# A change to a kernel

A Trainium2 kernel in raw Bass. Each change is traced through the code before it is run; then its result is given, and at the end why.

## The inputs

From the reference program:

~~~python
kernel_name = 'mk_vit_tower_cls_d2_tok_img768_r4_e0205b'
~~~

The reference program's inputs, by name, type and shape:

~~~text
x: float32 [16, 3, 128, 128]
cls_tok: float32 [1, 1, 192]
L0_tok_w_patch: float32 [768, 192]
L0_tok_b_patch: float32 [192]
L0_tok_g1: float32 [192]
L0_tok_beta1: float32 [192]
L0_tok_w_qkv: float32 [192, 2304]
L0_tok_w_out: float32 [768, 192]
L0_tok_b_out: float32 [192]
L0_tok_g2: float32 [192]
L0_tok_beta2: float32 [192]
L0_tok_w_ff1: float32 [192, 768]
L0_tok_b_ff1: float32 [768]
L0_tok_w_ff2: float32 [768, 192]
L0_tok_b_ff2: float32 [192]
L0_attn_W_attn: float32 [192, 576]
L0_attn_b_attn: float32 [576]
L0_ffn_gumbel_weights: float32 [3]
L0_ffn_n1l_g: float32 [192]
L0_ffn_n1l_b: float32 [192]
L0_ffn_n1s_g: float32 [192]
L0_ffn_n1s_b: float32 [192]
L0_ffn_w_qkv: float32 [192, 576]
L0_ffn_w_proj: float32 [192, 192]
L0_ffn_b_proj: float32 [192]
L0_ffn_n2l_g: float32 [192]
L0_ffn_n2l_b: float32 [192]
L0_ffn_n2s_g: float32 [192]
L0_ffn_n2s_b: float32 [192]
L0_ffn_w_fc1: float32 [192, 768]
L0_ffn_b_fc1: float32 [768]
L0_ffn_w_fc2: float32 [768, 192]
L0_ffn_b_fc2: float32 [192]
L1_attn_x_r: float32 [6, 192]
L1_attn_x_w: float32 [6, 192]
L1_attn_x_k: float32 [6, 192]
L1_attn_x_v: float32 [6, 192]
L1_attn_x_a: float32 [6, 192]
L1_attn_x_g: float32 [6, 192]
L1_attn_w0: float32 [6, 192]
L1_attn_w1: float32 [6, 192, 64]
L1_attn_w2: float32 [6, 64, 192]
L1_attn_a0: float32 [6, 192]
L1_attn_a1: float32 [6, 192, 64]
L1_attn_a2: float32 [6, 64, 192]
L1_attn_v0: float32 [6, 192]
L1_attn_v1: float32 [6, 192, 32]
L1_attn_v2: float32 [6, 32, 192]
L1_attn_g1: float32 [6, 192, 128]
L1_attn_g2: float32 [6, 128, 192]
L1_attn_k_k: float32 [6, 192]
L1_attn_k_a: float32 [6, 192]
L1_attn_r_k: float32 [6, 3, 64]
L1_attn_W_r: float32 [6, 192, 192]
L1_attn_W_k: float32 [6, 192, 192]
L1_attn_W_v: float32 [6, 192, 192]
L1_attn_W_o: float32 [6, 192, 192]
L1_attn_ln_x_w: float32 [6, 192]
L1_attn_ln_x_b: float32 [6, 192]
L1_attn_ln1_w: float32 [6, 192]
L1_attn_ln1_b: float32 [6, 192]
L1_attn_ln2_w: float32 [6, 192]
L1_attn_ln2_b: float32 [6, 192]
L1_attn_c_x_k: float32 [6, 192]
L1_attn_W_ck: float32 [6, 192, 768]
L1_attn_W_cv: float32 [6, 768, 192]
L1_ffn_router_w: float32 [16, 192]
L1_ffn_router_b: float32 [16]
L1_ffn_corr_bias: float32 [16]
L1_ffn_gWg: float32 [16, 192, 96]
L1_ffn_gbg: float32 [16, 96]
L1_ffn_gWu: float32 [16, 192, 96]
L1_ffn_gbu: float32 [16, 96]
L1_ffn_gWd: float32 [16, 96, 192]
L1_ffn_gbd: float32 [16, 192]
L1_ffn_sWg: float32 [192, 192]
L1_ffn_sbg: float32 [192]
L1_ffn_sWu: float32 [192, 192]
L1_ffn_sbu: float32 [192]
L1_ffn_sWd: float32 [192, 192]
L1_ffn_sbd: float32 [192]
~~~

## The kernel

This version passes the check below. Parts that the changes do not touch are left out, as marked.

~~~python
from contextlib import ExitStack
D = 192
B = 16
HALVES = 2
S = 2
NB = B // HALVES // S
NTOK = 64
T = NTOK + 1
CT = NB * NTOK
C = NB * T
NH = 12
LAYERS = 6
# ... lines 13 to 19 left out
    assert len(set(names)) == len(names) <= len(pool)
    return dict(zip(names, pool)), range(pool[0].num, pool[0].num + len(names))
# ... lines 22 to 28 stand in the diff
    return ap.broadcast_to([*ap.shape[:axis], n, *ap.shape[axis + 1:]])
def by_batch(ap):
    return ap.rearrange("p a (b t) -> p a b t", b=NB)
def build(nc, dram, stop=99):
# ... lines 33 to 39 left out
    with outer:
        def sbuf(ctx, name, *shape):
            return ctx.enter_context(nc.sbuf_tensor(name, [128, *shape], F32))
        def field(buf, fields, name):
            at = 0
            for n, shape in fields:
                size = 1
                for k in shape:
                    size *= k
                if n == name:
                    part = buf[:, at:at + size]
                    if len(shape) == 2:
                        part = part.rearrange("p (a b) -> p a b", a=shape[0])
                    if len(shape) == 3:
                        part = part.rearrange("p (a b c) -> p a b c", a=shape[0], b=shape[1])
                    return part
                at += size
            raise KeyError(name)
        pool = [outer.enter_context(nc.semaphore(f"signal{n}")) for n in range(MAX_SIGNALS)]
        assert [p.num - pool[0].num for p in pool] == list(range(MAX_SIGNALS))
        psum = outer.enter_context(nc.psum_tensor("psum", [128, 8, 512], F32))
# ... lines 61 to 66 stand in the diff
        def stream(buf):
            return lambda s: buf[:, :, s]
# ... lines 69 to 79 stand in the diff
                dve.tensor_tensor(xc(s), x(s), spread(stat(s), 1, 2), ALU.subtract).then_inc(sm[p + "_centred"], 1)
            for s in range(S):
                dve.wait_ge(sm[p + "_rstd"], s + 1)
                dve.wait_ge(sm[p + "_centred"], S)
                dve.tensor_tensor(xn(s), xc(s), spread(rstd(s), 1, 2), ALU.mult).then_inc(sm[p + "_scaled"], 1)
        def norm_scalar(act, sm, p, xc, sq, stat, rstd, e=0):
            for s in range(S):
                act.wait_ge(sm[p + "_centred"], s + 1)
                act.activation(sq(s), xc(s), ACT.Square).then_inc(sm[p + "_squared"], 1)
            act.preload_act_table_set("natural_log_exp_and_others")
            for s in range(S):
                act.wait_ge(sm[p + "_var"], s + 1)
                act.activation(rstd(s), stat(s), ACT.Ln, bias=eps[:, e:e + 1]).then_inc(sm[p + "_log"], 1)
                act.wait_ge(sm[p + "_log"], s + 1)
                act.activation(rstd(s), rstd(s), ACT.Exp, scale=-0.5).then_inc(sm[p + "_rstd"], 1)
        def affine_scalar(act, sm, p, xn, out, gain, shift):
            for s in range(S):
                act.wait_ge(sm[p + "_scaled"], s + 1)
                for m in range(2):
                    last = act.activation(out(s)[:, m], xn(s)[:, m], ACT.Identity,
# ... lines 100 to 104 left out
        with ExitStack() as ctx:
            sm, used = semaphores(pool, "consts_in cleared")
            with nc.Block() as block:
                @block.sync
                def _(sp):
                    sp.dma_start(consts[:, :], dram["consts"][:, :]).then_inc(sm["consts_in"], 16)
# ... lines 111 to 119 left out
        with ExitStack() as ctx:
            wt = sbuf(ctx, "tok_weights", width(TOK_FIELDS))
            def w(name):
                return field(wt, TOK_FIELDS, name)
# ... lines 124 to 129 left out
            sq = sbuf(ctx, "tok_squared", 2, S, CT)
            rstd = sbuf(ctx, "tok_rstd", S, CT)
            hn = sbuf(ctx, "hn", 2, S, CT)
# ... lines 133 to 146 left out
            def stat(s):
                return psum[:, 4 + s, 0:CT]
# ... lines 149 to 152 left out
            with nc.Block() as block:
# ... lines 154 to 161 left out
                def _(pe):
# ... lines 163 to 170 left out
                    norm_tensor(pe, sm, "n1", stream(t), stream(sq), stat)
                    pe.wait_ge(sm["w_attn"], 16)
                    for s in range(S):
                        pe.wait_ge(sm["n1_affine"], s + 1)
                        for g in range(6):
                            if s:
                                pe.wait_ge(sm["q_copied" if g < 3 else "k_copied"], g % 3 + 1)
                            for e in range(2):
                                m = 2 * g + e
                                last = project(pe, [psum[:, g, CT * e:CT * e + CT]], w("w_qk")[:, :, 128 * m:128 * m + 128], hn[:, :, s])
                            last.then_inc(sm["qk_made"], 1)
                    for b in range(S * NB):
                        if b >= 2:
                            pe.wait_ge(sm["v_copied"], b - 1)
                        s, c = b // NB, b % NB * NTOK
                        for e in range(2):
# ... lines 187 to 193 stand in the diff
                        pe.wait_ge(sm["k_copied"], 3 * (p // 2 + 1) if p >= 2 else 6)
                        if p >= 2:
# ... lines 196 to 254 left out
                def _(dve):
# ... lines 256 to 261 left out
                    for b in range(S * NB):
                        dve.wait_ge(sm["v_made"], b + 1)
# ... lines 264 to 344 left out
        with ExitStack() as ctx:
            wt = sbuf(ctx, "relu_weights", width(RELU_FIELDS))
            def w(name):
                return field(wt, RELU_FIELDS, name)
            xc = sbuf(ctx, "relu_centred", 2, S, C)
            sq = sbuf(ctx, "relu_squared", 2, S, C)
# ... lines 351 to 356 left out
            xn = xc
            sm, used = semaphores(pool, "w_in " + norm_sems("n1") + "qk_made q_copied k_copied v_made v_copied "
                                  "scores_made att_ready o_made o_copied turned h_new")
            def stat(s):
                return psum[:, 6 + s, 0:C]
            def scores(n):
                return psum[0:T, 4 * (n % 2):4 * (n % 2) + 4, 0:3 * T]
            with nc.Block() as block:
# ... lines 365 to 368 left out
                def _(pe):
                    norm_tensor(pe, sm, "n1", stream(H), stream(sq), stat)
                    pe.wait_ge(sm["w_in"], 16)
                    for s in range(S):
                        pe.wait_ge(sm["n1_scaled"], s + 1)
                        for m in range(6):
                            if s:
                                pe.wait_ge(sm["q_copied" if m < 3 else "k_copied"], m % 3 + 1)
                            project(pe, [psum[:, m, 0:C]], w("w_qk")[:, :, 128 * m:128 * m + 128], xn[:, :, s]).then_inc(sm["qk_made"], 1)
                    pe.wait_ge(sm["n1_rstd"], S)
                    for n in range(S * NB):
                        if n >= 2:
                            pe.wait_ge(sm["v_copied"], n - 1)
# ... lines 382 to 388 stand in the diff
                            pe.wait_ge(sm["k_copied"], 3 * S)
                            pe.wait_ge(sm["v_copied"], S * NB)
# ... lines 391 to 400 left out
                    for n in range(S * NB):
# ... lines 402 to 410 left out
                        pe.transpose(psum[0:64, 4 * (n % 2) + 1, 384:384 + T], o[0:T, n % 2, 128:D], ident[0:T, 0:T]).then_inc(sm["turned"], 1)
                @block.vector
                def _(dve):
# ... lines 414 to 419 left out
                    for n in range(S * NB):
                        dve.wait_ge(sm["v_made"], n + 1)
                        dve.tensor_tensor(vt[0:T, n], psum[0:T, 6 + n % 2, 0:D], w("b_v")[0:T], ALU.add).then_inc(sm["v_copied"], 1)
# ... lines 423 to 438 left out
                def _(act):
# ... lines 440 to 445 left out
                    for n in range(S * NB):
# ... lines 447 to 449 left out
                        act.activation(o[0:T, n % 2], psum[0:T, 4 * (n % 2), 256:256 + D], ACT.Copy).then_inc(sm["o_copied"], 1)
            nc.all_engine_barrier(sems_to_clear=used)
        KEEP = (192, 96, 64)
        with ExitStack() as ctx:
            wt = sbuf(ctx, "ffn_weights", width(FFN_FIELDS))
            own = sbuf(ctx, "ffn_own", width(OWN_FIELDS))
            def w(name):
                return field(wt, FFN_FIELDS, name)
# ... lines 458 to 466 left out
            sq = sbuf(ctx, "ffn_squared", 2, S, C)
            hn = sbuf(ctx, "ffn_hn", 2, S, C)
# ... lines 469 to 476 left out
            of = sbuf(ctx, "ffn_of", 2, S, C)
# ... lines 478 to 483 left out
            N = S * NB
            def stat(s):
                return psum[:, 6 + s, 0:C]
# ... lines 487 to 489 left out
            with nc.Block() as block:
# ... lines 491 to 495 left out
                def _(gps):
                    gps.memset(w_fc2s[:, :, :, :], 0.0).then_inc(sm["merging"], 1)
                    gps.wait_ge(sm["w_in"], 32)
                    gps.wait_ge(sm["merging"], 1)
                    step = [1]
                    def link(ins):
                        step[0] += 1
                        ins.then_inc(sm["merging"], 1)
                        gps.wait_ge(sm["merging"], step[0])
                    link(gps.tensor_scalar(w_proj[:, :, :], w("w_proj"), coef[:, 0:1], None, ALU.mult))
                    link(gps.tensor_scalar(b_proj[:, :], w("b_proj"), coef[:, 0:1], None, ALU.mult))
                    link(gps.tensor_scalar(b_fc2[:, :], w("b_fc2"), coef[:, 0:1], None, ALU.mult))
                    link(gps.tensor_scalar(w_fc2[:, :, :], w("w_fc2"), coef[:, 0:1], None, ALU.mult))
                    for i in (1, 2):
                        n = KEEP[i]
                        c = coef[0:n, i:i + 1]
                        for out, whole in ((w_proj[0:n, 0, 0:n], w("w_proj")[0:n, 0, 0:n]), (b_proj[0:n, 0:1], w("b_proj")[0:n, 0:1]),
                                           (b_fc2[0:n, 0:1], w("b_fc2")[0:n, 0:1])):
                            part = merge[0:n, 0:out.shape[1]]
                            link(gps.tensor_scalar(part, whole, c, None, ALU.mult))
                            link(gps.tensor_tensor(out, out, part, ALU.add))
                        link(gps.tensor_scalar(w_fc2s[:, i - 1, :, 0:n], w("w_fc2")[:, :, 0:n], coef[:, i:i + 1], None, ALU.mult))
                    gps.memset(merge[:, 0:1], 0.0).then_inc(sm["merged"], 1)
                @block.tensor
                def _(pe):
                    norm_tensor(pe, sm, "n1", stream(H), stream(sq), stat)
                    pe.wait_ge(sm["n1_scaled"], S)
                    norm_tensor(pe, sm, "n2", stream(z), stream(sq), stat)
                    pe.wait_ge(sm["w_in"], 32)
                    for s in range(S):
                        pe.wait_ge(sm["n2_affine"], s + 1)
                        for m in range(6):
                            if s:
                                pe.wait_ge(sm["q_copied" if m < 3 else "k_copied"], m % 3 + 1)
                            project(pe, [psum[:, m, 0:C]], w("w_qk")[:, :, 128 * m:128 * m + 128], hn[:, :, s]).then_inc(sm["qk_made"], 1)
                    for n in range(N):
                        if n >= 2:
                            pe.wait_ge(sm["v_copied"], n - 1)
# ... lines 534 to 540 stand in the diff
                            pe.wait_ge(sm["k_copied"], 3 * S)
                            pe.wait_ge(sm["v_copied"], N)
# ... lines 543 to 552 left out
                    for n in range(N):
                        i, bank = n % 2, 4 * (n % 2)
# ... lines 555 to 557 left out
                        for h in range(NH):
                            last = pe.transpose(psum[0:T, bank + h // 6, T * (h % 6):T * (h % 6) + T],
# ... lines 560 to 569 left out
                        pe.transpose(psum[0:64, bank + 3, 128:128 + T], o[0:T, i, 128:D], ident[0:T, 0:T]).then_inc(sm["turned"], 1)
                    pe.wait_ge(sm["merged"], 1)
                    pe.wait_ge(sm["of_copied"], N)
                    for s in range(S):
                        project(pe, [psum[:, 2 * s + m, 0:C] for m in range(2)], w_proj, of[:, :, s]).then_inc(sm["projected"], 1)
# ... lines 575 to 601 left out
                def _(dve):
# ... lines 603 to 609 left out
                    for n in range(N):
                        dve.wait_ge(sm["v_made"], n + 1)
                        dve.tensor_copy(vt[0:T, n], psum[0:T, 6 + n % 2, 0:D]).then_inc(sm["v_copied"], 1)
# ... lines 613 to 656 left out
                def _(act):
# ... lines 658 to 669 left out
                    for n in range(N):
                        i, bank = n % 2, 4 * (n % 2)
# ... lines 672 to 677 left out
                        act.activation(probsT[0:T, i], psum[0:T, bank:bank + 2, 0:6 * T], ACT.Copy).then_inc(sm["probsT_copied"], 1)
                        act.wait_ge(sm["turned"], n + 1)
                        act.activation(of[:, 0, s, c:c + T], psum[:, bank + 3, 0:T], ACT.Copy)
                        act.activation(of[0:64, 1, s, c:c + T], psum[0:64, bank + 3, 128:128 + T], ACT.Copy).then_inc(sm["of_copied"], 1)
# ... lines 682 to 690 left out
        with ExitStack() as rwkv:
            x = sbuf(rwkv, "x", 2, S, C)
            vf = sbuf(rwkv, "v_first", 2, S, C)
            xn = sbuf(rwkv, "xn", 2, S, NB, T + 1)
# ... lines 695 to 697 left out
            sq = sbuf(rwkv, "squared", 2, S, C)
            rstd = sbuf(rwkv, "rstd", 2, S, C)
            xx = sbuf(rwkv, "xx", 2, S, C)
            mixed = [sbuf(rwkv, "x" + n, 2, S, C) for n in "rkvwag"]
            r, k, v, kf, gate, thw, tha, thv, kk, kb = [sbuf(rwkv, n, 2, S, C) for n in
                ("r", "k_raw", "v", "k_final", "gate", "tanh_w", "tanh_a", "tanh_v", "kk", "kk_a")]
            low = sbuf(rwkv, "low_rank", 4, S, C)
# ... lines 705 to 710 left out
            gram = sbuf(rwkv, "gram", S, 6, 2, 2, 64)
# ... lines 712 to 715 left out
            temp = sq
            def we(name):
                return field(early, EARLY_FIELDS, name)
            def wl(name):
                return field(late, LATE_FIELDS, name)
            def ve(name):
                return we("vec")[:, EARLY_VECS.index(name)]
            def vl(name):
                return wl("vec")[:, LATE_VECS.index(name)]
            def const(name):
                return field(consts, CONST_FIELDS, name)
            DENSE = [*(f"C hid{m}" for m in range(6)), *("A " + n for n in "r k v w1 a1 v1 g1 w2 a2 v2 g2".split())]
            def stat(s):
                return psum[:, 6 + s, 0:C]
            def tokens(s):
                return xn[:, :, s, :, 1:]
            with ExitStack() as ctx:
                sm, used = semaphores(pool, norm_sems("n0"))
# ... lines 734 to 740 stand in the diff
                        norm_tensor(pe, sm, "n0", stream(H), stream(sq), stat)
                    @block.vector
                    def _(dve):
                        norm_vector(dve, sm, "n0", stream(H), stream(xc), stat, lambda s: rstd[:, 0, s], stream(x))
                    @block.scalar
                    def _(act):
                        norm_scalar(act, sm, "n0", stream(xc), stream(sq), stat, lambda s: rstd[:, 0, s])
                nc.all_engine_barrier(sems_to_clear=used)
            A_STEPS = ["A mean", "A var", "A scale", "A shift", "A mix", "A r", "A k", "A v", "A w1", "A a1", "A v1", "A g1",
                       "A w2", "A a2", "A v2", "A g2", "A kk", "A rk", "A rkr", "A ab"]
            B_STEPS = ["B turn", "B gram", "B nv", *(f"B {part}{lv}" for lv in range(1, 6) for part in "wx"), "B u", "B y"]
# ... lines 752 to 761 left out
            def rwkv_block(steps, early_row, late_row):
# ... lines 763 to 776 left out
                def signal(name, s):
                    return sm[f"{name}_{s}"], 1
# ... lines 779 to 787 left out
                def bank(s, n):
                    return psum[:, 4 * s + n, 0:C]
# ... lines 790 to 793 left out
                with nc.Block() as block:
# ... lines 795 to 810 left out
                    def _(gps):
                        wait = waits(gps)
                        for step, s in steps:
                            if step == "A mean" and s == 0:
                                gps.wait_ge(sm["early_in"], 16)
                                gps.tensor_scalar(derived[:, 0:4, :], we("vec")[:, 0:4], 0.5, None, ALU.mult).then_inc(sm["derived"], 1)
                                gps.wait_ge(sm["derived"], 1)
                                gps.tensor_scalar(derived[:, 4, :], derived[:, 3, :], -1.0, 1.0, ALU.mult, ALU.add).then_inc(sm["derived"], 1)
                            elif step == "A rkr":
                                wait("v_steps", s, 5)
                                for m in range(2):
                                    for j in range(2):
                                        last = gps.tensor_copy(vp[:, m, s, 1 - j:NB:2], by_batch(v[:, :, s])[:, m, j:NB:2, 0:64])
                                last.then_inc(*signal("v_packed", s))
# ... lines 825 to 846 stand in the diff
                                q0, u = 64 * j, 2 * h + bp
                                last = pe.matmul(psum[q0:q0 + 64, 4 * s + n, 64 * u:64 * u + 64], left(q0, u, j), right(q0, u, j),
                                                 start=True, stop=True)
                            last.then_inc(*signal(made, s))
                        for step, s in steps:
# ... lines 852 to 861 stand in the diff
                                    pe.wait_ge(sm["early_in"], 16)
                                whole(s, we("W_r"), mixed[0], 0, "rkv_made")
                            elif step == "A k":
                                wait("mix_steps", s, 5)
                                whole(s, we("W_k"), mixed[1], 2, "rkv_made")
                            elif step == "A v":
                                wait("mix_steps", s, 7)
                                wait("r_copied", s)
                                whole(s, we("W_v"), mixed[2], 0, "rkv_made")
# ... lines 871 to 881 left out
                                wait("mix_steps", s, 13)
                                inner(s, "g1", 5, 128, 1, "inner_made")
# ... lines 884 to 901 stand in the diff
                                head_sums(s, "heads", temp, 2, "head_sums")
                            elif step == "A rk":
# ... lines 904 to 910 left out
                            elif step == "B turn":
# ... lines 912 to 914 left out
                                for bp in range(2):
                                    for m, rows in enumerate((128, 64)):
                                        c = D * bp + 128 * m
                                        last = pe.transpose(psum[:, 4 * s + 3, c:c + rows],
                                                            vp[0:rows, m, s, 2 * bp:2 * bp + 2].rearrange("p b t -> p (b t)"), ident[0:rows, 0:rows])
# ... lines 920 to 950 left out
                            elif step == "B y":
                                wait("u_copied", s)
                                for h, bp, j, b in units():
                                    n, r0, c = 2 * h + bp, head_rows(h), 256 * (h // 2) + 64 * b
                                    last = pe.matmul(psum[r0:r0 + 64, 4 * s, c:c + 64], uv[:, s, j, n], gram[:, s, n, j, 1], start=True, stop=True)
# ... lines 956 to 960 left out
                            elif step == "C var":
                                wait("gn_squared", s)
                                head_sums(s, "headavg", sq, 2, "gn_sums")
                            elif step == "C o":
                                if s == 0:
                                    pe.wait_ge(sm["late_in"], 16)
                                wait("gate_steps", s, 2)
# ... lines 968 to 977 stand in the diff
                                    wait("mix2_steps", s, 2)
                                if m >= 2:
                                    wait("relu_done", s, m - 1)
                                project(pe, [bank(s, 2 + m % 2)], wl("W_ck")[:, :, 128 * m:128 * m + 128], xx[:, :, s]).then_inc(*signal("hid_made", s))
                            elif step == "C out":
                                for i in range(6):
                                    wait("hid_ready", s, i + 1)
                                    for m in range(2):
                                        last = pe.matmul(bank(s, m), wl("W_cv")[:, i, 128 * m:128 * m + 128], hid[:, i, s],
# ... lines 987 to 989 left out
                    def _(dve):
                        wait = waits(dve)
                        for step, s in steps:
                            if step == "A mean":
                                wait("n1_sums", s)
                                dve.tensor_tensor(xc[:, :, s], x[:, :, s], spread(bank(s, 2), 1, 2), ALU.subtract).then_inc(*signal("n1_steps", s))
# ... lines 996 to 998 left out
                            elif step == "A shift":
                                wait("n1_affine", s)
                                dve.tensor_tensor(by_batch(xx[:, :, s]), xn[:, :, s, :, 0:T], tokens(s), ALU.subtract).then_inc(*signal("mix_steps", s))
# ... lines 1002 to 1010 left out
                            elif step == "A a1":
                                wait("inner_made", s, 2)
                                dve.tensor_copy(low[0:64, 1, s], psum[0:64, 4 * s + 3, 0:C]).then_inc(*signal("a1_copied", s))
                            elif step == "A v1":
                                wait("inner_made", s, 3)
                                dve.tensor_copy(low[0:32, 2, s], psum[0:32, 4 * s, 0:C]).then_inc(*signal("v1_copied", s))
                            elif step == "A g1":
                                wait("g1_tanh", s)
                                dve.tensor_scalar(low[:, 3, s], low[:, 3, s], 0.5, 0.5, ALU.mult, ALU.add).then_inc(*signal("g1_ready", s))
                            elif step == "A w2":
                                wait("outer_tanh", s)
                                dve.tensor_scalar(thw[:, :, s], thw[:, :, s], -RATE / 2, -RATE / 2, ALU.mult, ALU.add).then_inc(*signal("decay_steps", s))
# ... lines 1023 to 1033 left out
                            elif step == "A g2":
                                wait("outer_made", s, 4)
# ... lines 1036 to 1039 left out
                            elif step == "A rk":
                                wait("v_copied", s)
                                wait("outer_tanh", s, 3)
                                dve.tensor_tensor(xx[:, :, s], v[:, :, s], vf[:, :, s], ALU.subtract).then_inc(*signal("v_steps", s))
                                wait("v_steps", s, 1)
                                dve.scalar_tensor_tensor(vf[:, :, s], xx[:, :, s], we("first"), vf[:, :, s], ALU.mult, ALU.add).then_inc(*signal("v_steps", s))
                                wait("v_steps", s, 2)
                                dve.tensor_tensor(xx[:, :, s], vf[:, :, s], v[:, :, s], ALU.subtract).then_inc(*signal("v_steps", s))
                                wait("v_steps", s, 3)
                                dve.scalar_tensor_tensor(xx[:, :, s], thv[:, :, s], 1.0, xx[:, :, s], ALU.add, ALU.mult).then_inc(*signal("v_steps", s))
# ... lines 1050 to 1061 left out
                            elif step == "A ab":
                                wait("kk_ready", s)
                                wait("decays", s)
                                dve.scalar_tensor_tensor(kb[:, :, s], tha[:, :, s], 1.0, kk[:, :, s], ALU.add, ALU.mult).then_inc(*signal("a_ready", s))
# ... lines 1066 to 1073 left out
                            elif step == "B gram":
# ... lines 1075 to 1085 left out
                                dve.tensor_tensor(XT[:, s], XT[:, s], spread(const("eye"), 1, 6), ALU.add).then_inc(*signal("xt_ready", s))
                                wait("xt_ready", s)
                                dve.transpose(X_[:, s], XT[:, s]).then_inc(*signal("x_ready", s))
                            elif step[:3] == "B w":
                                lv = int(step[3])
                                wait("w_made", s, lv)
                                dve.tensor_tensor(W_[:, s], block_of(s, 0), spread(const("level")[:, lv], 1, 6), ALU.mult).then_inc(*signal("w_ready", s))
# ... lines 1093 to 1101 left out
                            elif step == "B y":
                                wait("y_made", s)
                                part = by_batch(y[:, :, s])[..., 1:T]
                                dve.tensor_tensor(part, part, psum[:, 4 * s, :].rearrange("p (m b t) -> p m b t", m=2, b=NB), ALU.add).then_inc(*signal("y_ready", s))
# ... lines 1106 to 1119 left out
                            elif step == "C n mean":
                                wait("n2_sums", s)
                                dve.tensor_tensor(xc[:, :, s], x[:, :, s], spread(bank(s, 2), 1, 2), ALU.subtract).then_inc(*signal("n2_steps", s))
# ... lines 1123 to 1125 left out
                            elif step == "C n shift":
                                wait("n2_affine", s)
                                dve.tensor_tensor(by_batch(xx[:, :, s]), xn[:, :, s, :, 0:T], tokens(s), ALU.subtract).then_inc(*signal("mix2_steps", s))
                                wait("mix2_steps", s)
                                for m in range(2):
                                    part = by_batch(xx[:, :, s])[:, m]
# ... lines 1132 to 1141 left out
                    def _(act):
                        wait = waits(act)
                        def inverse_root(s, p, src, out, e):
                            wait(p + "_sums", s, 2)
                            act.activation(out, src, ACT.Ln, bias=eps[:, e:e + 1]).then_inc(*signal(p + "_root", s))
                            wait(p + "_root", s)
                            act.activation(out, out, ACT.Exp, scale=-0.5).then_inc(*signal(p + "_root", s))
                        def squared(s, p):
                            wait(p + "_steps", s)
                            act.activation(sq[:, :, s], xc[:, :, s], ACT.Square).then_inc(*signal(p + "_squared", s))
# ... lines 1152 to 1157 left out
                        def half_tanh(s, i, n, out):
                            wait("outer_made", s, i + 1)
# ... lines 1160 to 1163 left out
                        for step, s in steps:
# ... lines 1165 to 1179 left out
                            elif step == "A w1":
                                wait("inner_made", s)
                                act.activation(low[0:64, 0, s], psum[0:64, 4 * s + 2, 0:C], ACT.Tanh).then_inc(*signal("w1_tanh", s))
                            elif step == "A g1":
                                wait("inner_made", s, 4)
                                act.activation(low[:, 3, s], bank(s, 1), ACT.Tanh, scale=0.5).then_inc(*signal("g1_tanh", s))
# ... lines 1186 to 1202 left out
                            elif step == "A kk":
# ... lines 1204 to 1210 left out
                                act.activation(rstd[:, :, s], rstd[:, :, s], ACT.Exp, scale=-0.5, bias=eps[:, 2:3]).then_inc(*signal("kk_root", s))
# ... lines 1212 to 1248 left out
                            elif step[:5] == "C hid":
                                m = int(step[5])
                                wait("hid_made", s, m + 1)
                                act.activation(hid[:, m, s], bank(s, 2 + m % 2), ACT.Relu).then_inc(*signal("relu_done", s))
# ... lines 1253 to 1265 left out
        with ExitStack() as moe:
            xn = sbuf(moe, "moe_xn", 2, S, C)
            cT = sbuf(moe, "weights_of_experts", S, C)
            experts = sbuf(moe, "experts", EXP_GROUP, width(EXPERT_FIELDS))
            with ExitStack() as ctx:
                wt = sbuf(ctx, "moe_weights", width(MOE_FIELDS))
                sq = sbuf(ctx, "moe_squared", 2, S, C)
                rstd = sbuf(ctx, "moe_rstd", S, C)
                N = S * NB
                score, choice = [sbuf(ctx, n, N, NEXP) for n in ("score", "choice")]
                high, low = [sbuf(ctx, n, N * 4, 2) for n in ("pair_max", "pair_min")]
# ... lines 1277 to 1281 left out
                hs = sbuf(ctx, "shared_hidden", 2, S, C)
                sm, used = semaphores(pool, "w_in experts_in " + norm_sems("n1") + "logits steps tanh_done chosen c_turned c_copied "
                                      "gate_made up_made silu_done hidden_ready out_made h_new")
                def w(name):
                    return field(wt, MOE_FIELDS, name)
                def stat(s):
                    return psum[:, 6 + s, 0:C]
                with nc.Block() as block:
# ... lines 1290 to 1296 left out
                    def _(pe):
                        norm_tensor(pe, sm, "n1", stream(H), stream(sq), stat)
                        pe.wait_ge(sm["w_in"], 16)
                        pe.wait_ge(sm["n1_scaled"], S)
                        for n in range(N):
# ... lines 1302 to 1308 stand in the diff
                            project(pe, [psum[:, 2 + 4 * s + m, 0:C] for m in range(2)], w("sWg"), xn[:, :, s]).then_inc(sm["gate_made"], 1)
                        for s in range(S):
                            if s == 0:
                                pe.wait_ge(sm["steps"], 1)
                            project(pe, [psum[:, 4 * s + m, 0:C] for m in range(2)], w("sWu"), xn[:, :, s]).then_inc(sm["up_made"], 1)
                        pe.wait_ge(sm["chosen"], 1)
                        pe.wait_ge(sm["silu_done"], S)
                        for n in range(N):
                            s, c = n // NB, n % NB * T
                            last = pe.transpose(psum[0:NEXP, 2 + 4 * s, c:c + T], choice[0:T, n], ident[0:T, 0:T])
                        last.then_inc(sm["c_turned"], 1)
                        for s in range(S):
                            pe.wait_ge(sm["hidden_ready"], s + 1)
                            pe.wait_ge(sm["c_copied"], S)
                            for m in range(2):
# ... lines 1324 to 1330 stand in the diff
                    def _(dve):
                        norm_vector(dve, sm, "n1", stream(H), stream(xn), stat, lambda s: rstd[:, s], stream(xn))
                        at = [0]
                        def link(ins):
                            at[0] += 1
                            ins.then_inc(sm["steps"], 1)
                            dve.wait_ge(sm["steps"], at[0])
# ... lines 1338 to 1340 left out
                        link(dve.tensor_tensor(score[P_], psum[P_, 0, 0:NEXP * N].rearrange("p (n e) -> p n e", n=N),
                                               spread(w("router_b")[P_], 1, N), ALU.add))
                        dve.wait_ge(sm["tanh_done"], 1)
                        link(dve.tensor_scalar(score[P_], score[P_], 0.5, 0.5, ALU.mult, ALU.add))
                        link(dve.tensor_tensor(choice[P_], score[P_], spread(w("corr")[P_], 1, N), ALU.add))
                        pairs = choice[P_].rearrange("p n (g a b) -> p (n g) a b", g=4, a=2)
                        dve.tensor_tensor(high[P_], pairs[:, :, :, 0], pairs[:, :, :, 1], ALU.max)
                        link(dve.tensor_tensor(low[P_], pairs[:, :, :, 0], pairs[:, :, :, 1], ALU.min))
# ... lines 1349 to 1401 left out
            with nc.Fori(0, NEXP // EXP_GROUP) as turn, ExitStack() as ctx:
# ... lines 1403 to 1406 left out
                def w(e, name):
                    return field(experts[:, e], EXPERT_FIELDS, name)
                with nc.Block() as block:
# ... lines 1410 to 1417 left out
                    def _(pe):
# ... lines 1419 to 1425 left out
                        for e in range(EXP_GROUP):
                            for s in range(S):
                                if e:
                                    pe.wait_ge(sm["hidden_ready"], S * (e - 1) + s + 1)
# ... lines 1430 to 1436 stand in the diff
                                pe.wait_ge(sm["silu_done"], S * e + s + 1)
                                pe.matmul(psum[0:NI, s, 0:C], w(e, "row")[0:NEXP], cT[0:NEXP, s], start=True, stop=True).then_inc(sm["c_spread"], 1)
# ... lines 1439 to 1468 left out
        with ExitStack() as ctx:
            sm, used = semaphores(pool, "stored")
            with nc.Block() as block:
                @block.sync
                def _(sp):
                    sp.dma_start(dram["out"][bass.ds(half, 1)].rearrange("a p n -> p (a n)"),
# ... lines 1475 to 1481 stand in the diff
TOK_FIELDS = [("w_patch", (6, PADM)), ("vec", (2, len(TOK_VECS))), ("b_ff1", (6,)),
              ("w_qk", (2, 1536)), ("w_v", (2, 768)),
# ... lines 1484 to 1486 left out
EARLY_FIELDS = [("vec", (len(EARLY_VECS), 2)), ("first", (1,)), ("W_r", (2, PADM)), ("W_k", (2, PADM)), ("W_v", (2, PADM)),
                ("w1", (2, 64)), ("a1", (2, 64)), ("v1", (2, 32)), ("g1", (2, 128)),
                ("w2", (PADM,)), ("a2", (PADM,)), ("v2", (PADM,)), ("g2", (PADM,))]
LATE_FIELDS = [("vec", (len(LATE_VECS), 2)), ("W_o", (2, PADM)), ("W_ck", (2, 768)), ("W_cv", (6, PADM))]
MOE_FIELDS = [("router", (2, NEXP)), ("router_b", (NEXP,)), ("corr", (NEXP,)), ("sWg", (2, PADM)), ("sWu", (2, PADM)),
              ("sWd", (2, PADM)), ("bias", (3, 2)), ("gbd", (PADM,))]
# ... lines 1493 to 1528 left out
def constants():
# ... lines 1530 to 1535 left out
    gram = np.block([[own, other], [other, own]])
    level = np.stack([((b // n) % 2 == 1) & (a // n == b // n - 1) for n in (1, 2, 4, 8, 16, 32)], axis=1)
    first = ((a % 2 == 1) & (b == a - 1))
    heads = (np.arange(128)[:, None] // 64 == np.arange(128)[None] // 64) * 1.0
# ... lines 1540 to 1546 stand in the diff
        "below16": every((np.arange(16)[None] < np.arange(16)[:, None]) * 1.0)})
def kernel(**inputs):
# ... lines 1549 to 1556 left out
    wv = tok["w_qkv"][:, 1536:].reshape(D, 6, 2, 64).transpose(0, 2, 1, 3).reshape(D, 768)
    arrays = {
        "patches": x, "consts": constants(), "cls": rows2(i["cls_tok"].reshape(D)),
        "tok": pack(TOK_FIELDS, {
            "w_patch": tiles(cols(tok["w_patch"])), "vec": rows2(np.stack([tok[n] for n in TOK_VECS], axis=-1)),
            "b_ff1": tiles(tok["b_ff1"]), "w_qk": rows2(tok["w_qkv"][:, :1536]), "w_v": rows2(wv),
# ... lines 1563 to 1624 left out
~~~

## The check

Each version is built for the chip and then run in the instruction-level simulator with its race detector on. The run must end, and the outputs must be finite and agree with the reference within bounds. A version can fail by a data race, a semaphore race, a deadlock, NaN or inf, wrong values, a read of memory that it has not written, or a refusal by the build. The simulator fills memory that was never written with NaN and refuses most reads of bytes that still belong to an earlier tile. The race detector takes semaphore waits and drains, with what follows from them, as order. Queue order serves between TensorE's matmuls and transposes, except in the row-tile case below; on another engine it does not order a compute instruction's write after an earlier compute instruction's read, whatever the distance. It also counts as data races, when nothing orders them, two engines on one PSUM bank and 32-partition quadrant, reads included; two matmuls from different row tiles of one tiling mode into one bank and quadrant; and two Pool instructions in which different Q7 cores both read or both write the same 16 partitions, the cores being counted from each operand's start partition. A wait on an engine's compute instruction covers its earlier compute instructions. Most reads of SBUF or PSUM bytes last written under another tensor's name are refused, padding included.

## Change 1, to the kernel above

~~~diff
--- before.py
+++ after.py
@@ -22,7 +22,7 @@
 def project(pe, outs, w, x):
     for m, out in enumerate(outs):
         pe.matmul(out, w[:, 0, 128 * m:128 * m + 128], x[:, 0], start=True, stop=False)
-        last = pe.matmul(out, w[0:64, 1, 128 * m:128 * m + 128], x[0:64, 1], start=False, stop=True)
+        last = pe.matmul(out, w[:, 1, 128 * m:128 * m + 128], x[:, 1], start=False, stop=True)
     return last
 def spread(ap, axis, n):
     ap = ap.unsqueeze(axis)
@@ -61,6 +61,7 @@
         flat = psum[:, :, :].rearrange("p a b -> p (a b)")
         consts = sbuf(outer, "consts", width(CONST_FIELDS))
         avg = field(consts, CONST_FIELDS, "avg")
+        avg1 = field(consts, CONST_FIELDS, "avg1")
         ident = field(consts, CONST_FIELDS, "ident")
         eps = field(consts, CONST_FIELDS, "eps")
         H = sbuf(outer, "H", 2, S, C)
@@ -69,11 +70,11 @@
         def norm_tensor(pe, sm, p, x, sq, stat):
             for s in range(S):
                 pe.matmul(stat(s), avg[:, :], x(s)[:, 0], start=True, stop=False)
-                pe.matmul(stat(s), avg[0:64, :], x(s)[0:64, 1], start=False, stop=True).then_inc(sm[p + "_mean"], 1)
+                pe.matmul(stat(s), avg1[:, :], x(s)[:, 1], start=False, stop=True).then_inc(sm[p + "_mean"], 1)
             for s in range(S):
                 pe.wait_ge(sm[p + "_squared"], s + 1)
                 pe.matmul(stat(s), avg[:, :], sq(s)[:, 0], start=True, stop=False)
-                pe.matmul(stat(s), avg[0:64, :], sq(s)[0:64, 1], start=False, stop=True).then_inc(sm[p + "_var"], 1)
+                pe.matmul(stat(s), avg1[:, :], sq(s)[:, 1], start=False, stop=True).then_inc(sm[p + "_var"], 1)
         def norm_vector(dve, sm, p, x, xc, stat, rstd, xn):
             for s in range(S):
                 dve.wait_ge(sm[p + "_mean"], s + 1)
@@ -187,7 +188,7 @@
                             out = psum[64 * e:64 * e + 64, 6 + b % 2, 0:384]
                             wv = w("w_v")[:, :, 384 * e:384 * e + 384]
                             pe.matmul(out, hn[:, 0, s, c:c + 64], wv[:, 0], start=True, stop=False)
-                            last = pe.matmul(out, hn[0:64, 1, s, c:c + 64], wv[0:64, 1], start=False, stop=True)
+                            last = pe.matmul(out, hn[:, 1, s, c:c + 64], wv[:, 1], start=False, stop=True)
                         last.then_inc(sm["v_made"], 1)
                     def make_scores(p):
                         pe.wait_ge(sm["q_copied"], 3 * (p // 2 + 1))
@@ -382,7 +383,7 @@
                         s, c = n // NB, n % NB * T
                         out = psum[0:T, 6 + n % 2, 0:D]
                         pe.matmul(out, xn[:, 0, s, c:c + T], w("w_v")[:, 0], start=True, stop=False)
-                        pe.matmul(out, xn[0:64, 1, s, c:c + T], w("w_v")[0:64, 1], start=False, stop=True).then_inc(sm["v_made"], 1)
+                        pe.matmul(out, xn[:, 1, s, c:c + T], w("w_v")[:, 1], start=False, stop=True).then_inc(sm["v_made"], 1)
                     def make_scores(n):
                         if n == 0:
                             pe.wait_ge(sm["q_copied"], 3 * S)
@@ -534,7 +535,7 @@
                         s, c = n // NB, n % NB * T
                         out = psum[0:T, 6 + n % 2, 0:D]
                         pe.matmul(out, hn[:, 0, s, c:c + T], w("w_v")[:, 0], start=True, stop=False)
-                        pe.matmul(out, hn[0:64, 1, s, c:c + T], w("w_v")[0:64, 1], start=False, stop=True).then_inc(sm["v_made"], 1)
+                        pe.matmul(out, hn[:, 1, s, c:c + T], w("w_v")[:, 1], start=False, stop=True).then_inc(sm["v_made"], 1)
                     def make_scores(n):
                         if n == 0:
                             pe.wait_ge(sm["q_copied"], 3 * S)
@@ -734,7 +735,7 @@
                 with nc.Block() as block:
                     @block.gpsimd
                     def _(gps):
-                        for part in (vf, xn, thw, tha, thv):
+                        for part in (vf, xn, thw, tha, thv, low):
                             gps.memset(part[:], 0.0)
                     @block.tensor
                     def _(pe):
@@ -825,22 +826,22 @@
                     @block.tensor
                     def _(pe):
                         wait = waits(pe)
-                        def sums(s, w, src, bank, made):
-                            pe.matmul(bank, w[:, :], src[:, 0, s], start=True, stop=False)
-                            pe.matmul(bank, w[0:64, :], src[0:64, 1, s], start=False, stop=True).then_inc(*signal(made, s))
+                        def sums(s, src, bank, made):
+                            pe.matmul(bank, avg[:, :], src[:, 0, s], start=True, stop=False)
+                            pe.matmul(bank, avg1[:, :], src[:, 1, s], start=False, stop=True).then_inc(*signal(made, s))
                         def head_sums(s, w, src, n, made):
-                            for m, rows in enumerate((128, 64)):
-                                last = pe.matmul(bank(s, n + m), const(w)[0:rows, :], src[0:rows, m, s], start=True, stop=True)
+                            for m in range(2):
+                                last = pe.matmul(bank(s, n + m), const(w)[:, :], src[:, m, s], start=True, stop=True)
                             last.then_inc(*signal(made, s))
                         def whole(s, w, src, n, made):
                             project(pe, [bank(s, n), bank(s, n + 1)], w, src[:, :, s]).then_inc(*signal(made, s))
                         def inner(s, w, i, rows, n, made):
                             out = psum[0:rows, 4 * s + n, 0:C]
                             pe.matmul(out, we(w)[:, 0], mixed[i][:, 0, s], start=True, stop=False)
-                            pe.matmul(out, we(w)[0:64, 1], mixed[i][0:64, 1, s], start=False, stop=True).then_inc(*signal(made, s))
-                        def widen(s, w, i, rows, n, made):
+                            pe.matmul(out, we(w)[:, 1], mixed[i][:, 1, s], start=False, stop=True).then_inc(*signal(made, s))
+                        def widen(s, w, i, n, made):
                             for m in range(2):
-                                last = pe.matmul(bank(s, n + m), we(w)[0:rows, 128 * m:128 * m + 128], low[0:rows, i, s], start=True, stop=True)
+                                last = pe.matmul(bank(s, n + m), we(w)[:, 128 * m:128 * m + 128], low[:, i, s], start=True, stop=True)
                             last.then_inc(*signal(made, s))
                         def square(s, n, left, right, made):
                             for h, bp, j, b in units():
@@ -852,10 +853,10 @@
                             if step == "A mean":
                                 if follows("A", "C", s):
                                     wait("x_new", s)
-                                sums(s, avg, x, bank(s, 2), "n1_sums")
+                                sums(s, x, bank(s, 2), "n1_sums")
                             elif step == "A var":
                                 wait("n1_squared", s)
-                                sums(s, avg, sq, bank(s, 2), "n1_sums")
+                                sums(s, sq, bank(s, 2), "n1_sums")
                             elif step == "A r":
                                 wait("mix_steps", s, 3)
                                 if s == 0:
@@ -884,18 +885,18 @@
                             elif step == "A w2":
                                 wait("w1_tanh", s)
                                 wait("a1_copied", s)
-                                widen(s, "w2", 0, 64, 2, "outer_made")
+                                widen(s, "w2", 0, 2, "outer_made")
                             elif step == "A a2":
                                 wait("v1_copied", s)
                                 wait("g1_tanh", s)
-                                widen(s, "a2", 1, 64, 0, "outer_made")
+                                widen(s, "a2", 1, 0, "outer_made")
                             elif step == "A v2":
                                 wait("outer_tanh", s)
-                                widen(s, "v2", 2, 32, 2, "outer_made")
+                                widen(s, "v2", 2, 2, "outer_made")
                             elif step == "A g2":
                                 wait("g1_ready", s)
                                 wait("outer_tanh", s, 2)
-                                widen(s, "g2", 3, 128, 0, "outer_made")
+                                widen(s, "g2", 3, 0, "outer_made")
                             elif step == "A kk":
                                 wait("k_squared", s)
                                 wait("outer_tanh", s, 3)
@@ -968,10 +969,10 @@
                                 whole(s, wl("W_o"), y, 0, "o_made")
                             elif step == "C n mean":
                                 wait("x_att", s)
-                                sums(s, avg, x, bank(s, 2), "n2_sums")
+                                sums(s, x, bank(s, 2), "n2_sums")
                             elif step == "C n var":
                                 wait("n2_squared", s)
-                                sums(s, avg, sq, bank(s, 2), "n2_sums")
+                                sums(s, sq, bank(s, 2), "n2_sums")
                             elif step[:5] == "C hid":
                                 m = int(step[5])
                                 if m == 0:
@@ -1302,7 +1303,7 @@
                             s, c = n // NB, n % NB * T
                             out = psum[0:T, 0, NEXP * n:NEXP * n + NEXP]
                             pe.matmul(out, xn[:, 0, s, c:c + T], w("router")[:, 0], start=True, stop=False)
-                            last = pe.matmul(out, xn[0:64, 1, s, c:c + T], w("router")[0:64, 1], start=False, stop=True)
+                            last = pe.matmul(out, xn[:, 1, s, c:c + T], w("router")[:, 1], start=False, stop=True)
                         last.then_inc(sm["logits"], 1)
                         pe.wait_ge(sm["n1_rstd"], S)
                         for s in range(S):
@@ -1324,7 +1325,7 @@
                                 out = psum[:, 4 * s + m, 0:C]
                                 c = slice(128 * m, 128 * m + 128)
                                 pe.matmul(out, w("sWd")[:, 0, c], hs[:, 0, s], start=True, stop=False)
-                                pe.matmul(out, w("sWd")[0:64, 1, c], hs[0:64, 1, s], start=False, stop=False)
+                                pe.matmul(out, w("sWd")[:, 1, c], hs[:, 1, s], start=False, stop=False)
                                 last = pe.matmul(out, w("gbd")[0:NEXP, c], cT[0:NEXP, s], start=False, stop=True)
                             last.then_inc(sm["out_made"], 1)
                     @block.vector
@@ -1430,7 +1431,7 @@
                                 for bank, name in ((s, "gate"), (2 + s, "up")):
                                     out = psum[0:NI, bank, 0:C]
                                     pe.matmul(out, w(e, name)[:, 0], xn[:, 0, s], start=True, stop=False)
-                                    pe.matmul(out, w(e, name)[0:64, 1], xn[0:64, 1, s], start=False, stop=True).then_inc(sm[name + "_made"], 1)
+                                    pe.matmul(out, w(e, name)[:, 1], xn[:, 1, s], start=False, stop=True).then_inc(sm[name + "_made"], 1)
                             if e:
                                 down(e - 1)
                             for s in range(S):
@@ -1475,7 +1476,7 @@
                                  H[:, :, :, :].rearrange("p a b c -> p (a b c)")).then_inc(sm["stored"], 16)
                     sp.wait_ge(sm["stored"], 16)
             nc.all_engine_barrier(sems_to_clear=used)
-CONST_FIELDS = [("avg", (128,)), ("ident", (128,)), ("eps", (4,)), ("causal", (T,)), ("gram", (256,)),
+CONST_FIELDS = [("avg", (128,)), ("avg1", (128,)), ("ident", (128,)), ("eps", (4,)), ("causal", (T,)), ("gram", (256,)),
                 ("level", (6, 64)), ("first", (64,)), ("eye", (64,)), ("heads", (128,)), ("headavg", (128,)),
                 ("runs", (C,)), ("below4", (4, 4)), ("below16", (16, 16))]
 TOK_VECS = ["b_patch", "g1", "beta1", "b_out", "g2", "beta2", "b_ff2"]
@@ -1540,7 +1541,7 @@
     runs = np.broadcast_to((np.arange(C) % T != 0) * 1.0, (128, C))
     every = lambda m: np.broadcast_to(m, (128, *m.shape))
     return pack(CONST_FIELDS, {
-        "avg": np.full((128, 128), 1 / D, f), "ident": np.eye(128), "eps": np.broadcast_to(np.array([1e-5, 64e-5, 10 * np.log(2), 0.5]), (128, 4)),
+        "avg": np.full((128, 128), 1 / D, f), "avg1": np.full((64, 128), 1 / D, f), "ident": np.eye(128), "eps": np.broadcast_to(np.array([1e-5, 64e-5, 10 * np.log(2), 0.5]), (128, 4)),
         "causal": (k <= q) * 0.25, "gram": gram, "level": two(level * 1.0), "first": two(first * 1.0),
         "eye": two(np.eye(64)), "heads": heads, "headavg": heads / 64, "runs": runs,
         "below4": every((np.arange(4)[None] < np.arange(4)[:, None]) * 1.0),
~~~

### Trace

1. The hunks, in order.
- `project`: the second matmul contracts over 128 partitions of `w[:, 1]` and `x[:, 1]` instead of 0:64. Every caller is touched.
- New constant view `avg1` in `consts`.
- `norm_tensor`: `avg1[:, :]` against `x(s)[:, 1]` and `sq(s)[:, 1]`.
- V matmuls of the tok, relu and ffn blocks: `hn`, `xn` and `w_v` read on 128 partitions.
- n0 block: `low` joins the GpSimd memset list.
- `sums` uses `avg`, `avg1`; `head_sums`, `inner` and `widen` read 128 rows; calls lose an argument.
- MoE router, `sWd` and expert gate/up matmuls read chunk 1 on 128 partitions.
- `CONST_FIELDS` gains `avg1` (128 floats); `constants()` fills it with a (64, 128) array.
No semaphore, PSUM bank or output shape changes.

2. What the change demands. D = 192 is 128 + 64, so partitions 64:128 of chunk 1 are padding. Each matmul widened on chunk 1 now reads that padding in its activation. A zero weight cancels a finite value only: 0 times NaN is NaN. Every moving or stationary activation must therefore have been written on partitions 64:128 of chunk 1, under its own name, before the matmul.

3. Legality and space. All new operands are fp32 SBUF views starting at partition 0 with 128 rows. Outputs are unchanged, with C = 260 columns and CT = 256, inside one bank. `consts` grows by 512 bytes per partition; the total cannot be formed from the printed lines. The new signatures match their calls: `sums(s, x, bank(s, 2), "n1_sums")` has four arguments, `widen(s, "w2", 0, 2, "outer_made")` five. Nothing printed is refused by the build.

4. Weights. Is the padding written? `consts[:, :]` arrives by one DMA over all 128 partitions and the whole width, so `avg1` is written. `pack`, `rows2` and `tiles` are left out, so the padding value and the handling of a 64-row array are not shown. `two(np.eye(64))` and `every(...)` expand other constants to 128 rows by hand, while `avg1` depends on `pack` to pad it.

5. Norm inputs. `dve.tensor_tensor(xc(s), x(s), spread(stat(s), 1, 2), ALU.subtract)` reads `x(s)` on 128 partitions and both chunks, and writes `xc(s)` likewise. So `t`, `H`, `z` and `x` already hold written padding, and the final DMA stores the whole of `H`. `act.activation(sq(s), xc(s), ACT.Square)` writes all of `sq(s)`. With zero padding in `x`, the padding of `xc` is minus the mean and that of `sq` is its square: finite, and nonzero. This explains `avg1`: its rows 64:128 must be zero, where `avg` would add 64 false terms. With `avg1` padded by zeros, the mean and variance stay as before.

6. `xn` and `hn`. `norm_vector` writes `xn(s)` whole. `affine_scalar` writes `out(s)[:, m]` for m = 0, 1 on all partitions, so `hn[:, 1, s]` is written in the tok and ffn blocks. The QK `project` calls, the three V matmuls and the router read written, finite padding, behind the unchanged waits on `n1_affine`, `n1_scaled` and `n2_affine`.

7. The ffn output projection: `project(pe, [psum[:, 2 * s + m, 0:C] for m in range(2)], w_proj, of[:, :, s])`. The second matmul now reads `of[:, 1, s]`, partitions 0:128, columns 0:260. Who writes it? The ScalarE loop over n = 0..7 has two copies:
`act.activation(of[:, 0, s, c:c + T], psum[:, bank + 3, 0:T], ACT.Copy)` and
`act.activation(of[0:64, 1, s, c:c + T], psum[0:64, bank + 3, 128:128 + T], ACT.Copy)`.
For n = 0: s = 0, columns 0:65. For n = 3: s = 0, columns 195:260. For n = 7: s = 1, columns 195:260. Chunk 0 is filled on 128 partitions; chunk 1 only on 0:64, which matches the transpose into `psum[0:64, bank + 3, 128:128 + T]`.

8. Does anything else fill `of[64:128, 1]`? The printed GpSimd program of the ffn block runs from `def _(gps)` to `@block.tensor` with two memsets, on `w_fc2s` and `merge[:, 0:1]`; neither is `of`. The diff adds one buffer to a memset, `low`, and no hunk names `of`. The old `project` read `x[0:64, 1]`, so the passing code needed no such fill. VectorE lines 603 to 609 and 613 to 656 are left out. On the printed lines, partitions 64:128 of `ffn_of` chunk 1 are never written under that name.

9. Follow it to the read. TensorE passes `wait_ge(sm["merged"], 1)` and `wait_ge(sm["of_copied"], N)` with N = 8; both counts are reached as before. For s = 0, m = 0 the first matmul reads `of[:, 0, 0]`, fully written. The second reads `of[:, 1, 0]`, whose upper 64 partitions times 260 columns are unwritten. `ffn_of` is allocated after `tok_weights`, `relu_weights` and the other tok and relu buffers were freed. `tok_weights` alone holds at least 6·PADM + 3072 + 1536 floats per partition and the other freed buffers add to that, so the address range is likely reused and those bytes carry an earlier tensor's name. The check refuses such a read, padding included. Bytes never touched would be unwritten memory, and a read of memory that it has not written fails the check too. No schedule avoids the read.

10. `w_proj` itself is written whole by `gps.tensor_scalar(w_proj[:, :, :], w("w_proj"), coef[:, 0:1], None, ALU.mult)`, ordered through `merged`. The stationary side is sound; the moving side carries the fault.

11. Earlier blocks. Tok lines 196 to 254 may call `project` on further buffers; they are left out. A fault there would be of the same kind.

12. Later places, briefly. `low` is written on 0:64, 0:64, 0:32 and all rows for i = 0..3. The new memset covers the rest and is ordered by the `all_engine_barrier` ending the n0 block; it shares no bytes with its neighbouring memsets. `head_sums` with m = 1 reads `temp` (which is `sq`), written whole in the n0 norm; `heads` is block-diagonal, so output rows 0:64 are unchanged, while rows 64:128 turn from zeros into sums of padding. `xx` is written on all partitions at "A shift". The writers of `mixed`, `y` and `hs` are partly left out. All of these come after the ffn block.

13. Weighing. The read of `of[64:128, 1, s]` in the ffn projection is certain on every schedule, and no printed line writes those bytes. It precedes anything in the RWKV and MoE parts. A refused read of stale or unwritten bytes ranks first; NaN in `H` ranks second, should the bytes be fresh and the read let through. The forecast is a refusal at the second matmul of `project` on `of[:, 1, 0]`.

Verdict before the run: it reads memory that it has not written, or goes out of bounds (chance of passing: 7 in 100).

### Result

The version read memory that it had not written, or went out of bounds.

~~~text
RuntimeError: Attempt to read data for sbuf tensor ffn_of (id: 50) accessed memory that's potentially conflicting with
  - k (line 42, 
~~~

## Trying a fix

Steps 7 to 9 found this fault. `ffn_of` is the buffer `of`; line 42 is the allocation in `sbuf`, and the cut text leaves the earlier tensor's identity open. Zeros are needed in `of[64:128, 1]`, ordered before `project`; GpSimd can supply them behind `merged`.

~~~diff
--- before.py
+++ after.py
@@ -517,4 +517,5 @@
                             link(gps.tensor_tensor(out, out, part, ALU.add))
                         link(gps.tensor_scalar(w_fc2s[:, i - 1, :, 0:n], w("w_fc2")[:, :, 0:n], coef[:, i:i + 1], None, ALU.mult))
+                    link(gps.memset(of[64:128, 1, :, :], 0.0))
                     gps.memset(merge[:, 0:1], 0.0).then_inc(sm["merged"], 1)
                 @block.tensor
~~~

The memset fills exactly the rows that the ScalarE copies leave, so no writes overlap. TensorE waits for `merged`, whose instruction follows the memset. Its start at partition 64 shifts the Q7 cores, but the waits of `link` on both sides separate it from other Pool work. No space is added. The remaining risk is a hidden second fault in left-out writers of `mixed`, `y` or `hs`, or in how `pack` pads. Chance of passing: 77 in 100.

The patched version stopped with an error in the simulator.

~~~text
AssertionError: Valid range for Ln on the Scalar Engine is [-1.8446744073709552e19, 1.8446744073709552e19], got 1.4574238e27
~~~

### A second try, on top of the first

The `ffn_of` refusal is gone; a second fault that it hid now shows. A ScalarE `Ln` received 1.4574238e27, though its magnitude limit is about 1.8e19; the message names no line. The likely source is `head_sums`. `heads` and `headavg` are filled on all 128 rows, so for m = 1 the widened matmul puts sums of the source's padding into output rows 64:128. With 64 rows those outputs were zero, as the block-diagonal weights vanish there. `sq` of `y` is the likely operand: "B y" adds `psum[:, 4 * s, :]` on 128 partitions, while three 64-row heads leave rows 64:128 of the second half to older PSUM data. Norm sums are safe if `avg1` is zero-padded. The head sums must exclude padding whoever writes it, so only this hunk's row range is restored; it covers both `heads` and `headavg`.

~~~diff
--- before.py
+++ after.py
@@ -832,6 +832,6 @@
                             pe.matmul(bank, avg1[:, :], src[:, 1, s], start=False, stop=True).then_inc(*signal(made, s))
                         def head_sums(s, w, src, n, made):
-                            for m in range(2):
-                                last = pe.matmul(bank(s, n + m), const(w)[:, :], src[:, m, s], start=True, stop=True)
+                            for m, rows in enumerate((128, 64)):
+                                last = pe.matmul(bank(s, n + m), const(w)[0:rows, :], src[0:rows, m, s], start=True, stop=True)
                             last.then_inc(*signal(made, s))
                         def whole(s, w, src, n, made):
~~~

Head sums on chunk 1 again give zeros in rows 64:128, so the following `Ln` sees what it saw in the passing kernel. Counts, banks and waits stay the same. `W_o` still reads the padding of `y`: a finite value times a zero weight is harmless, but inf or NaN would spread. Left-out writers of `y`, `mixed` and `hs` may hide a further fault, which keeps the chance short of certain. Chance of passing: 80 in 100.

The patched version passed the check.

The run confirms that the fill together with the 64-row head sums passes in the simulator; the patched version was not run on a chip. Both faults are cured, and the widening of `head_sums` for m = 1 is given up. The operand behind `Ln` is not shown: `sq` of `y` was a guess resting partly on left-out lines. The add in "B y" could also be limited to the live rows.

## Why change 1 failed

The deciding rule is the check's: most reads of SBUF or PSUM bytes last written under another tensor's name are refused, padding included. The old `x[0:64, 1]` in `project` protected the ffn projection, because it stayed inside the rows that ScalarE writes.

The second fault has another rule: written, finite padding is sure to be harmless only where the weights on it are zero. `avg1`, if padded by zeros, meets that. `heads` and `headavg` do not: their block on rows and columns 64:128 is 1 or 1/64, so 128-row sums carry padding into output rows 64:128. The old `[0:rows]` slices kept it out. The pass after that one hunk bears out `head_sums` as the way in, though not which buffer held the large values.

On a chip (not run) the ffn matmul would read leftover bytes. Finite leftovers vanish if rows 64:128 of `w_proj` chunk 1 are zero, which depends on the left-out `rows2`; an inf or NaN would spread. Harm is therefore not settled.

The trace in hindsight. Steps 7 to 9 decided the first fault, and they hold. Step 8 rested on left-out VectorE lines holding no fill of `of`; the refusal bears that out. Step 9 inferred address reuse, and the message supports it: it names an earlier tensor, `k`, so the first try was wrong to call that tensor's identity open; only its block is left open, and whether the weight buffer used as the example in step 9 also overlaps is not shown. Step 11's doubt about the tok block is closed, since the run reached `ffn_of`. Steps 4 and 5 relied on the left-out `pack` padding `avg1` with zeros; the patched version keeps `avg1`, and its pass supports that in the simulator. Step 12 saw that rows 64:128 of the head sums turn from zeros into sums of padding, but did not follow them to the `Ln` behind them. The first failing run stopped before that place; the run after the first try reached an `Ln` out of range, and restoring the 64 rows removed it.

To carry over. When a matmul's contraction is widened from the live rows to all 128 partitions, list every operand that each caller passes and find the line that writes the padding rows under that tensor's name before the read. Zero weight rows do not excuse an unwritten operand. Where the weight rows are not zero, follow the padding's sum to each later reader, such as an `Ln` with a bounded range.
